# A change to a kernel

A Trainium2 kernel in Tile for eight cores. Each change is traced through the code before it is run; then its result is given, and at the end why.

## The inputs

From the reference program:

~~~python
kernel_name = 'mk_rec_standalone_d1_rec_r8_a6d737'
~~~

The reference program's inputs, by name, type and shape, before any split over the cores:

~~~text
r_x: bfloat16 [1024, 50, 300]
r_label_embedding: bfloat16 [1024, 200, 300]
L0_rec_w1: bfloat16 [300, 8]
L0_rec_b1: bfloat16 [8]
L0_rec_w2: bfloat16 [8, 1]
L0_rec_w3: bfloat16 [300, 8]
L0_rec_b3: bfloat16 [8]
L0_rec_w4: bfloat16 [8, 1]
L0_rec_w5: bfloat16 [600, 300]
L0_rec_b5: bfloat16 [300]
L0_rec_w6: bfloat16 [300, 300]
L0_rec_b6: bfloat16 [300]
L0_rec_w7: bfloat16 [44850, 300]
L0_rec_b7: bfloat16 [300]
L0_rec_w8: bfloat16 [600, 300]
L0_rec_b8: bfloat16 [300]
L0_rec_v: bfloat16 [300, 4]
~~~

## The kernel

This version passes the check below.

~~~python
import numpy as np
import ml_dtypes
import concourse.bass as bass
from concourse import mybir
from concourse.masks import make_identity
dt = mybir.dt
BF = dt.bfloat16
F32 = dt.float32
OP = mybir.AluOpType
AF = mybir.ActivationFunctionType
AX = mybir.AxisListType
S8 = ("core_a", "core_b", "hbm")
GROUPS = [list(range(8))]
E = 300
T, R = 6, 8
PAD = -4294967295.0
SPLIT = [(4, 12)] * 7 + [(5, 5)]
PIECES = ((0, 4), (4, 7), (7, 8))
def input_shard_spec():
    return {"r_x": (S8, None, None), "r_label_embedding": (S8, None, None)}
def _tables():
    blocks = []
    for jb in range(38):
        lo, hi = 1 + R * jb, min(R * jb + R, 299)
        j0 = min(lo, 292)
        for ib in range(50):
            i0 = T * ib
            if i0 >= hi:
                continue
            blocks.append((i0, j0, lo, hi))
    assert len(blocks) <= 1024
    idx = np.zeros((8, 128, 4 + T), np.int32)
    msk = np.zeros((8, 128, T, R), np.float32)
    for n in range(1024):
        c, p = n % 8, n // 8
        i0, j0, lo, hi = blocks[n] if n < len(blocks) else (0, 1, 1, 0)
        idx[c, p, 0], idx[c, p, 1], idx[c, p, 8], idx[c, p, 9] = i0, j0, E + i0, E + j0
        for a in range(T):
            i = i0 + a
            idx[c, p, 2 + a] = i * (599 - i) // 2 + j0 - i - 1
            for t in range(R):
                j = j0 + t
                if lo <= j <= hi and i < j:
                    msk[c, p, a, t] = 1.0
    assert idx.min() >= 0 and idx[:, :, 2:8].max() + R <= 44850
    return idx, msk
def kernel(tc, ins, outs):
    nc = tc.nc
    x, lab, w7 = ins["r_x"], ins["r_label_embedding"], ins["L0_rec_w7"]
    W = {k: ins["L0_rec_" + k] for k in ("w1", "b1", "w2", "w3", "b3", "w4", "w5", "b5", "w6", "b6", "b7", "w8", "b8", "v")}
    idx_np, msk_np = _tables()
    idx_d = nc.inline_tensor(idx_np, name="pair_idx")
    msk_d = nc.inline_tensor(msk_np, name="pair_msk")
    cst = np.zeros((128, 128 + 128), np.float32)
    for p in range(128):
        cst[p, (p % 16) * 8:(p % 16) * 8 + 8] = 1.0
        cst[p, 128 + (p % 8) * 16 + p // 8] = 1.0
    cst_d = nc.inline_tensor(cst.astype(ml_dtypes.bfloat16), name="sel_cst")
    bm_np = np.zeros((100, 2), np.float32)
    bm_np[:50, 0] = 1.0
    bm_np[50:, 1] = 1.0
    bm_d = nc.inline_tensor(bm_np, name="half_msk")
    hdr = [nc.dram_tensor(f"h_all{q}", [2, E, 256], BF) for q in range(2)]
    with (
        tc.sbuf_pool(name="const", bufs=1) as cp,
        tc.sbuf_pool(name="work", bufs=2) as wk,
        tc.psum_pool(name="ps", bufs=1) as pp,
    ):
        mine = [cp.tile([16, hi - lo, 200], BF, name=f"mine{lo}") for lo, hi in PIECES]
        every = [nc.dram_tensor(f"res_all{lo}", [8, hi - lo, 16, 200], BF) for lo, hi in PIECES]
        frs = [cp.tile([128, E], BF, name=f"fr{s}") for s in range(8)]
        with (
            tc.collective(
                replica_groups=GROUPS,
                shared_outs=[h[:, :, :] for h in hdr] + [f[:] for f in frs] + [e[:, :, :, :] for e in every],
                sems=10 + len(PIECES),
            ) as cc,
        ):
            _body(tc, nc, cc, cp, wk, pp, x, lab, w7, W, idx_d, msk_d, cst_d, bm_d, hdr, mine, every, frs, outs)
def _body(tc, nc, cc, cp, wk, pp, x, lab, w7, W, idx_d, msk_d, cst_d, bm_d, hdr, mine, every, frs, outs):
    V, A, G, P, SP = nc.vector, nc.scalar, nc.gpsimd, nc.tensor, nc.sync
    big = lambda nm: wk.tile([128, 25, E], BF, name=nm, tag="big", bufs=4)
    def psum(shape, dtype, nm, tag="mm", bufs=3):
        return pp.tile(shape, dtype, name=nm, tag=tag, bufs=bufs)
    xq = []
    def load_x(q, parts):
        xt = big(f"xt{q}")[0:100, 0:16, :]
        for lo, hi in parts:
            d = SP.dma_start(out=xt[:, lo:hi, :], in_=x[32 * q + 2 * lo:32 * q + 2 * hi].rearrange("(g t) n e -> (t n) g e", t=2))
        xq.append(xt)
        return d
    w13 = cp.tile([100, 2, 3, 8], BF, name="w13")
    w24 = cp.tile([8, 2], BF, name="w24")
    b13 = cp.tile([8, 2], BF, name="b13")
    it = cp.tile([128, 4 + T], dt.int32, name="it")
    with nc.allow_non_contiguous_dma(reason="small weights"):
        for h, (a, b) in enumerate((("w1", "w2"), ("w3", "w4"))):
            A.dma_start(out=w13[:, h], in_=W[a][:, :].rearrange("(c p) t -> p c t", p=100))
        A.dma_start(out=w24[:, 0:1], in_=W["w2"][:, :])
        load_x(0, ((0, 8), (8, 16)))
        SP.dma_start(out=w24[:, 1:2], in_=W["w4"][:, :])
        load_x(1, ((0, 16),))
        pid = G.partition_id()
        G.dma_start(out=it[:], in_=idx_d[bass.ds(pid, 1), :, :].rearrange("a p n -> (a p) n"))
        for h in range(2):
            G.dma_start(out=b13[:, h:h + 1], in_=W["b1" if h == 0 else "b3"][:].rearrange("(t o) -> t o", o=1))
    w5 = cp.tile([100, 6 * E + 28], BF, name="w5")
    SP.dma_start(out=w5[:, 0:6 * E].rearrange("p (c e) -> p c e", c=6), in_=W["w5"][:, :].rearrange("(c p) e -> p c e", p=100))
    load_x(2, ((0, 16),))
    load_x(3, ((0, 16),))
    bm = cp.tile([100, 2], F32, name="bm")
    SP.dma_start(out=bm[:], in_=bm_d[:, :])
    br = cp.tile([9, 100], BF, name="br")
    for k, b in enumerate(("b5", "b6", "b7")):
        SP.dma_start(out=br[3 * k:3 * k + 3, :], in_=W[b][:].rearrange("(c e) -> c e", c=3))
    mk = cp.tile([128, T, R], F32, name="mk")
    pid2 = SP.partition_id()
    SP.dma_start(out=mk[:], in_=msk_d[bass.ds(pid2, 1), :, :, :].rearrange("a p n m -> (a p) n m"))
    cs = cp.tile([128, 256], BF, name="cs")
    SP.dma_start(out=cs[:], in_=cst_d[:, :])
    b8 = cp.tile([1, E], BF, name="b8")
    SP.dma_start(out=b8[:], in_=W["b8"][:].rearrange("(o e) -> o e", o=1))
    w6 = cp.tile([100, 3, E], BF, name="w6")
    SP.dma_start(out=w6[:], in_=W["w6"][:, :].rearrange("(c p) e -> p c e", p=100))
    w8 = cp.tile([100, 6, E], BF, name="w8")
    SP.dma_start(out=w8[:], in_=W["w8"][:, :].rearrange("(c p) e -> p c e", p=100))
    sel = cs[:, 0:128]
    gat = cs[:, 128:256].rearrange("p (g b) -> p g b", g=8)
    lts = []
    st = {}
    def load_label(s_, gate):
        lt = big(f"lt{s_}")
        for lo, hi in ((0, 13), (13, 25)):
            d = SP.dma_start(out=lt[:, lo:hi, :], in_=lab[16 * s_:16 * (s_ + 1), :, :].rearrange("b (g k) u -> (b g) k u", g=8)[:, lo:hi, :])
            if lo == 0:
                tc.add_manual_dep(d.ins, gate.ins.name, mybir.DependencyInfo(mybir.DependencyClass.Sync, mybir.DependencyReason.DATA), reason="keep the DMA queues short for the exchanges")
        lts.append(lt)
    with tc.manual_schedule():
        warm = cp.tile([128, 512], BF, name="warm")
        V.memset(warm[:], 0.0)
        ones = cp.tile([1, 128], BF, name="ones")
        V.memset(ones[:], 1.0)
        ident = cp.tile([128, 128], BF, name="ident")
        make_identity(nc, ident[:])
        idf = cp.tile([100, 100], F32, name="idf")
        make_identity(nc, idf[:])
        V.memset(w5[:, 6 * E:], 0.0)
        xTs = [cp.tile([100, 828], BF, name=f"xT{k}") for k in range(6)]
        for xT in xTs:
            V.memset(xT[:, 800:], 0.0)
        tl = cp.tile([1, 8], F32, name="tl")
        A.activation(tl[:], ones[0:1, 0:8], AF.Exp)
        pw_ = psum([128, 512], F32, "pwarm", "acc", 2)
        def busy(n):
            for _ in range(n):
                P.matmul(pw_[:], lhsT=warm[:, 0:128], rhs=warm[:], start=True, stop=True)
        busy(9)
        pbds = [cp.tile([100, 4, 288], BF, name=f"pbd{q}") for q in range(2)]
        for q in range(2):
            G.memset(pbds[q][:], 0.0)
        vi = cp.tile([128, T * 4], BF, name="vi")
        vj = cp.tile([128, R * 4], BF, name="vj")
        off = lambda k: bass.IndirectOffsetOnAxis(ap=it[:, k:k + 1], axis=0)
        G.indirect_dma_start(out=vi[:], out_offset=None, in_=W["v"][:, :], in_offset=off(0))
        G.indirect_dma_start(out=vj[:], out_offset=None, in_=W["v"][:, :], in_offset=off(1))
        wt = [cp.tile([128, R, E], BF, name=f"wt{a}") for a in range(T)]
        def load_w7(a):
            st["w7", a] = G.indirect_dma_start(out=wt[a][:].rearrange("p r e -> p (r e)"), out_offset=None, in_=w7[:, :], in_offset=off(2 + a))
        for a in range(5):
            load_w7(a)
        gp = cp.tile([128, T, R, 4], F32, name="gp")
        vj4 = vj[:].rearrange("p (r c) -> p r c", c=4)
        for a in range(T):
            G.tensor_tensor(out=gp[:, a], in0=vj4, in1=vi[:, None, a * 4:(a + 1) * 4].to_broadcast([128, R, 4]), op=OP.mult)
        sela = cp.tile([128, 128, 8], BF, name="sela")
        G.tensor_copy(sela[:], ident[:, :, None].to_broadcast([128, 128, 8]))
        gg = cp.tile([128, T, R], F32, name="gg")
        def pair_g():
            V.tensor_reduce(out=gg[:], in_=gp[:], axis=AX.X, op=OP.add)
            V.tensor_tensor(out=gg[:], in0=gg[:], in1=mk[:], op=OP.mult)
        todo = {0: [], 1: [], 2: []}
        for a_ in range(T):
            for t_ in range(R):
                todo[2 if t_ == 6 else 1 if t_ == 4 else 0].append((a_, t_))
        def scale(eng, n):
            for _ in range(min(n, len(todo[eng]))):
                a, t = todo[eng].pop(0)
                o, sc = wt[a][:, t, :], gg[:, a, t:t + 1]
                if eng == 2:
                    G.tensor_scalar(o, o, sc, None, op0=OP.mult)
                elif eng == 1:
                    A.activation(o, o, AF.Copy, scale=sc)
                else:
                    V.tensor_scalar(o, o, sc, None, op0=OP.mult)
        wab = cp.tile([100, 3, 2, 2], BF, name="wab")
        bz = cp.tile([64, 1], F32, name="bz")
        bT = cp.tile([100, 9], F32, name="bT")
        def score_weights():
            pm = psum([128, 512], F32, "pm")
            wT = cp.tile([8, 2, E], BF, name="wT")
            for h in range(2):
                pw = psum([8, 3, 100], BF, "pw")
                for c in range(3):
                    P.transpose(pw[:, c, :], w13[:, h, c, :], ident[0:100, 0:100])
                V.tensor_copy(wT[:, h, :].rearrange("t (c e) -> t c e", c=3), pw[:])
            for h in range(2):
                for c in range(3):
                    P.matmul(pm[0:100, h * 3 + c:h * 3 + c + 1], lhsT=wT[:, h, c * 100:(c + 1) * 100], rhs=w24[:, h:h + 1], start=True, stop=True)
            pmv = pm[0:100, 0:6].rearrange("p (h c) -> p c h", c=3)
            V.tensor_copy(wab[:, :, :, 0], pmv)
            V.tensor_tensor(out=wab[:, :, :, 1], in0=pmv, in1=wab[:, :, :, 0], op=OP.subtract)
        def score_bias():
            b13x = cp.tile([8, 2, 2, 32], BF, name="b13x")
            V.memset(b13x[:], 0.0)
            for h in range(2):
                V.tensor_copy(b13x[:, h, h, :], b13[:, h:h + 1].to_broadcast([8, 32]))
            pm = psum([64, 1], F32, "pmb")
            for h in range(2):
                P.matmul(pm[:], lhsT=b13x[:, h].rearrange("t a b -> t (a b)"), rhs=w24[:, h:h + 1], start=(h == 0), stop=(h == 1))
            V.tensor_copy(bz[:], pm[:])
        def bias_T():
            pbt = psum([100, 9], BF, "pbt")
            P.transpose(pbt[:], br[:], ident[0:9, 0:9])
            V.tensor_copy(bT[:], pbt[:])
        def tr(u):
            q, hf = u // 2, u % 2
            for c in range(3):
                pt = psum([100, 8, 100], BF, "pt", "res", 1) if c == 2 else psum([100, 8, 100], BF, "pt", "tp", 2)
                if c == 2:
                    busy(1)
                for g in range(8):
                    P.transpose(pt[:, g, :], xq[q][:, 8 * hf + g, c * 100:(c + 1) * 100], ident[0:100, 0:100])
                xT = xTs[3 * hf + c][:, 0:800].rearrange("p (g m) -> p g m", g=8)
                if c == 1 and hf == 0:
                    V.tensor_copy(xT, pt[:])
                else:
                    A.copy(xT, pt[:])
        def score(u):
            if u % 4 == 0:
                st["sc", u // 4] = psum([128, 32, 2, 2], F32, "sc")
            sc = st["sc", u // 4]
            for g in range(8):
                for c in range(3):
                    P.matmul(sc[:, 8 * (u % 4) + g], lhsT=xTs[3 * (u % 2) + c][:, g * 100:g * 100 + 128], rhs=wab[:, c].rearrange("p h l -> p (h l)"), start=(c == 0), stop=(c == 2))
        def mask_ops(q):
            xu = xq[q].bitcast(dt.uint16)
            if q % 2 == 0:
                st["am", q // 2] = wk.tile([100, 32], F32, name="am")
                st["zz", q // 2] = wk.tile([100, 2, 2, 32], F32, name="zz")
            am, zz = st["am", q // 2], st["zz", q // 2]
            mm = wk.tile([100, 16, 284], dt.uint16, name="mm", tag="prod")
            flat = mm[:].rearrange("p g n -> p (g n)")
            m1, m2, m3, m4 = [flat[:, 16 * o:16 * (o + n)].rearrange("p (g n) -> p g n", g=16) for o, n in ((0, 150), (150, 76), (226, 38), (264, 20))]
            V.tensor_tensor(out=m1, in0=xu[:, :, 0:150], in1=xu[:, :, 150:300], op=OP.bitwise_or)
            yield
            V.tensor_tensor(out=m2, in0=m1[:, :, 0:76], in1=m1[:, :, 74:150], op=OP.bitwise_or)
            yield
            V.tensor_tensor(out=m3, in0=m2[:, :, 0:38], in1=m2[:, :, 38:76], op=OP.bitwise_or)
            yield
            V.tensor_tensor(out=m4, in0=m3[:, :, 0:20], in1=m3[:, :, 18:38], op=OP.bitwise_or)
            yield
            V.tensor_scalar(m4, m4, 0x7FFF, None, op0=OP.bitwise_and)
            yield
            V.tensor_reduce(out=am[:, 16 * (q % 2):16 * (q % 2) + 16], in_=m4, axis=AX.X, op=OP.max)
            yield
            if q % 2 == 1:
                V.tensor_scalar(zz[:, 1], am[:, None, :].to_broadcast([100, 2, 32]), 0.0, PAD, op0=OP.is_equal, op1=OP.mult)
            yield
        def step(gen, n=1):
            for _ in range(n):
                next(gen, None)
        def zsum(q):
            V.tensor_reduce(out=st["zz", q][:, 0].rearrange("p h g -> p g h"), in_=st["sc", q][0:100], axis=AX.X, op=OP.add)
        def z0(q):
            zz = st["zz", q]
            zt = psum([64, 2, 100], F32, "zt")
            for k in range(2):
                P.transpose(zt[:, k, :], zz[:, k].rearrange("p h g -> p (h g)"), idf[:])
            s = wk.tile([64, 100], F32, name="s")
            A.activation(s[:], zt[:, 0, :], AF.Exp, bias=bz[:])
            st["s", q] = s, zt
        def z1(q):
            s, zt = st["s", q]
            s2 = wk.tile([64, 2, 50], F32, name="s2")
            nm = wk.tile([64, 2], F32, name="nm")
            for t in range(2):
                V.tensor_tensor_reduce(out=s2[:, t], in0=zt[:, 1, 50 * t:50 * t + 50], in1=s[:, 50 * t:50 * t + 50], scale=-1.0, scalar=3.0e38, op0=OP.add, op1=OP.min, accum_out=nm[:, t:t + 1])
            pe = wk.tile([64, 2, 50], F32, name="pe")
            sm = wk.tile([64, 2], F32, name="sm")
            for t in range(2):
                A.activation(pe[:, t, :], s2[:, t], AF.Exp, scale=-1.0, bias=nm[:, t:t + 1], accum_out=sm[:, t:t + 1])
            st["pe", q] = pe, sm
        def z2(q):
            pe, sm = st["pe", q]
            rs = wk.tile([64, 2], F32, name="rs")
            V.reciprocal(rs[:], sm[:])
            pb = wk.tile([64, 2, 50], BF, name="pb")
            V.tensor_tensor(out=pb[:], in0=pe[:], in1=rs[:, :, None].to_broadcast([64, 2, 50]), op=OP.mult)
            st["pb", q] = pb
        def z3(q):
            pb = st["pb", q]
            ptr = psum([100, 2, 32], BF, "ptr")
            P.transpose(ptr[:].rearrange("p h g -> p (h g)"), pb[:].rearrange("p t n -> p (t n)"), ident[0:64, 0:64])
            pv = pbds[q][:].rearrange("p j (i x) -> p j i x", x=36)
            for t in range(2):
                V.tensor_scalar(pv[:, :, :, 2 * t:2 * t + 2], ptr[:].rearrange("p h (j i) -> p j i h", j=4), bm[:, t:t + 1], None, op0=OP.mult)
        def pool_q(q):
            pq = psum([128, E], F32, "pq", "acc", 2)
            for i in range(8):
                for j in range(4):
                    g = 8 * j + i
                    P.matmul(pq[32 * j:32 * j + 32, :], lhsT=pbds[q][:, j, 32 * i:32 * i + 32], rhs=xq[2 * q + g // 16][:, g % 16, :], start=(i == 0), stop=(i == 7), tile_position=(0, 32 * j), skip_group_check=True)
            qs = wk.tile([128, E], BF, name="qs")
            A.copy(qs[:], pq[:])
            st["qs", q] = qs
        def q_tr(q):
            qs = st["qs", q]
            pt = psum([100, 3, 128], BF, "qt")
            for c in range(3):
                P.transpose(pt[:, c, :], qs[:, c * 100:(c + 1) * 100], ident[:])
            qT = wk.tile([100, 2, 3, 64], BF, name="qT")
            pv = pt[:].rearrange("p c (b h) -> p h c b", h=2)
            V.tensor_copy(qT[:, 0], pv[:, 0])
            A.copy(qT[:, 1], pv[:, 1])
            st["qT", q] = qT
        hT = cp.tile([100, 3, 128], BF, name="hT")
        def dense_h(q):
            qT = st["qT", q]
            ph = psum([128, 3, 64], F32, "ph")
            for c in range(3):
                for k in range(6):
                    P.matmul(ph[:, c, :], lhsT=w5[:, k * E + c * 100:k * E + c * 100 + 128], rhs=qT[:, k // 3, k % 3, :], start=(k == 0), stop=(k == 5))
            hq = wk.tile([100, 2, 3, 32], BF, name="hq")
            V.tensor_tensor(out=hq[:].rearrange("p f c b -> p c f b"), in0=ph[0:100].rearrange("p c (f b) -> p c f b", f=2), in1=bT[:, 0:3, None, None].to_broadcast([100, 3, 2, 32]), op=OP.add)
            inc = cc.remote_dma_broadcast_einops(hdr[q][:, :, :].rearrange("f (c p) (r b) -> f c p r b", c=3, r=8), hq[:], remote_sem=cc.sems[q], repeat="R p f c b -> S f c p R b")
            cc.wait_inc(cc.sems[q], inc, acquire=[hdr[q][:, :, :]])
            A.copy(hT[:, :, 64 * q:64 * (q + 1)].rearrange("p c (f b) -> p f c b", f=2), hq[:])
        hab = {}
        def expand(k):
            src = hdr[k // 2][:, :, :].rearrange("f e n -> (f e) n")
            ha = cp.tile([128, T, 256], BF, name=f"ha{k}")
            hb = cp.tile([128, R, 256], BF, name=f"hb{k}")
            o = (8, 9) if k % 2 else (0, 1)
            st["ha", k] = G.indirect_dma_start(out=ha[:].rearrange("p t b -> p (t b)"), out_offset=None, in_=src, in_offset=off(o[0]))
            G.indirect_dma_start(out=hb[:].rearrange("p t b -> p (t b)"), out_offset=None, in_=src, in_offset=off(o[1]))
            hab[k] = ha, hb
        xas = {}
        def make_xa(s_, a):
            q, hf = s_ // 2, s_ % 2
            ha, hb = hab[q]
            xa = wk.tile([128, R, 128], BF, name="xa", bufs=8)
            bv = hb[:].rearrange("p t (r f b) -> p t r f b", r=8, f=2)[:, :, :, hf, :]
            av = ha[:].rearrange("p t (r f b) -> p t r f b", r=8, f=2)[:, :, :, hf, :]
            V.tensor_tensor(out=xa[:].rearrange("p t (r b) -> p t r b", r=8), in0=bv, in1=av[:, a:a + 1].to_broadcast([128, R, 8, 16]), op=OP.mult)
            xas[s_, a] = xa
        ms = [mask_ops(q) for q in range(4)]
        tr(0)
        tr(1)
        busy(1)
        score_weights()
        step(ms[0], 7)
        busy(2)
        score(0)
        busy(1)
        tr(2)
        step(ms[1], 2)
        score(1)
        busy(1)
        tr(3)
        step(ms[1], 5)
        score(2)
        busy(1)
        tr(4)
        step(ms[2], 1)
        score(3)
        zsum(0)
        busy(1)
        tr(5)
        score_bias()
        z0(0)
        step(ms[2], 1)
        z1(0)
        step(ms[2], 2)
        score(4)
        z2(0)
        busy(1)
        tr(6)
        step(ms[2], 3)
        bias_T()
        z3(0)
        score(5)
        busy(1)
        pool_q(0)
        step(ms[3], 1)
        busy(2)
        q_tr(0)
        step(ms[3], 1)
        busy(2)
        dense_h(0)
        expand(0)
        load_w7(5)
        expand(1)
        tr(7)
        step(ms[3], 5)
        pair_g()
        score(6)
        busy(1)
        score(7)
        scale(0, 4)
        zsum(1)
        busy(2)
        z0(1)
        scale(0, 3)
        z1(1)
        scale(0, 4)
        scale(1, 1)
        z2(1)
        busy(8)
        z3(1)
        scale(0, 6)
        scale(1, 2)
        busy(2)
        pool_q(1)
        scale(2, 4)
        busy(3)
        q_tr(1)
        scale(0, 6)
        scale(1, 1)
        busy(2)
        dense_h(1)
        make_xa(0, 0)
        make_xa(0, 1)
        scale(0, 3)
        make_xa(0, 2)
        scale(0, 4)
        make_xa(0, 3)
        scale(0, 6)
        scale(2, 2)
        scale(1, 2)
        expand(2)
        expand(3)
        def cross_mm(s_, a):
            if a == 0:
                st["pf", s_] = psum([128, E], F32, "pf", "acc", 2)
            for t in range(R):
                P.matmul(st["pf", s_][:], lhsT=xas[s_, a][:, t, :], rhs=wt[a][:, t, :], start=(a == 0 and t == 0), stop=(a == T - 1 and t == R - 1))
        def send_f(s_):
            fs = wk.tile([128, E], BF, name="fs")
            A.copy(fs[:], st["pf", s_][:])
            sem = cc.sems[2 + s_]
            inc = cc.remote_dma_broadcast_einops(frs[s_][:], fs[:], remote_sem=sem, rearrange="R (S b) e -> S (R b) e")
            cc.wait_inc(sem, inc, acquire=[frs[s_][:]])
        base = cp.tile([128, E], BF, name="base")
        def make_base():
            f6 = cp.tile([100, 3, 128], BF, name="f6")
            pf6 = psum([100, 3, 128], F32, "pf6")
            for c in range(3):
                for k in range(3):
                    P.matmul(pf6[:, c, :], lhsT=w6[:, k, c * 100:(c + 1) * 100], rhs=hT[:, k, :], start=(k == 0), stop=(k == 2))
            V.tensor_tensor(out=f6[:], in0=pf6[:], in1=bT[:, 3:6, None].to_broadcast([100, 3, 128]), op=OP.add)
            bTb = cp.tile([100, 3], BF, name="bTb")
            V.tensor_copy(bTb[:], bT[:, 6:9])
            pbo = psum([1, E], F32, "pbo")
            for c in range(3):
                P.matmul(pbo[:], lhsT=bTb[:, c:c + 1], rhs=w8[:, 3 + c, :], start=(c == 0), stop=(c == 2))
            bo = cp.tile([1, E], BF, name="bo")
            V.tensor_tensor(out=bo[:], in0=pbo[:], in1=b8[:], op=OP.add)
            st["base"] = f6, bo
        def make_base2():
            f6, bo = st["base"]
            pb = psum([128, E], F32, "pbase")
            for c in range(3):
                P.matmul(pb[:], lhsT=f6[:, c, :], rhs=w8[:, c, :], start=(c == 0), stop=False)
            P.matmul(pb[:], lhsT=ones[:], rhs=bo[:], start=False, stop=True)
            A.copy(base[:], pb[:])
        def out8_a(s_):
            pT = psum([100, 3, 128], F32, "pT")
            for c in range(3):
                P.matmul(pT[:, c, :], lhsT=frs[s_][:, c * 100:(c + 1) * 100], rhs=sel, start=True, stop=True)
            f7 = wk.tile([100, 3, 128], BF, name="f7")
            st["f7i", s_] = A.copy(f7[:], pT[:])
            st["f7", s_] = f7
        def out8_b(s_):
            f7 = st["f7", s_]
            po = psum([128, E], F32, "po")
            P.matmul(po[:], lhsT=sela[:, 16 * s_:16 * s_ + 16, :].rearrange("p b g -> p (b g)"), rhs=base[:], start=True, stop=False)
            for c in range(3):
                P.matmul(po[:], lhsT=f7[:, c, :], rhs=w8[:, 3 + c, :], start=False, stop=(c == 2))
            ob = wk.tile([128, E], BF, name="ob")
            A.copy(ob[:], po[:])
            st["ob", s_] = ob
            st["rr", s_] = wk.tile([128, 25], F32, name="rr", bufs=4)
            st["prod", s_] = wk.tile([128, 16, E], BF, name="prod", tag="prod")
        def lab_pool(s_):
            lt, ob, prod = lts[s_], st["ob", s_], st["prod", s_]
            NA, NP = SPLIT[s_]
            for k in range(NA, NA + NP, 2):
                n = min(2, NA + NP - k)
                G.tensor_tensor(out=prod[:, k:k + n, :], in0=lt[:, k:k + n, :], in1=ob[:, None, :].to_broadcast([128, n, E]), op=OP.mult)
        def lab_mul(s_):
            lt, ob, prod = lts[s_], st["ob", s_], st["prod", s_]
            NA = SPLIT[s_][0]
            V.tensor_tensor(out=prod[:, 0:NA, :], in0=lt[:, 0:NA, :], in1=ob[:, None, :].to_broadcast([128, NA, E]), op=OP.mult)
        def lab_ttr(s_, lo, hi):
            lt, ob, rr = lts[s_], st["ob", s_], st["rr", s_]
            for k in range(25 - hi, 25 - lo):
                junk = wk.tile([128, E], BF, name="junk")
                V.tensor_tensor_reduce(out=junk[:], in0=lt[:, k, :], in1=ob[:], scale=1.0, scalar=0.0, op0=OP.mult, op1=OP.add, accum_out=rr[:, k:k + 1])
        def lab_acc(s_, lo, hi):
            prod, rr = st["prod", s_], st["rr", s_]
            for k in range(lo, hi):
                junk2 = wk.tile([128, E], BF, name="junk2")
                A.activation(junk2[:], prod[:, k, :], AF.Copy, accum_out=rr[:, k:k + 1])
        def finish_lab(s_):
            rb = wk.tile([128, 25], BF, name="rb")
            V.tensor_copy(rb[:], st["rr", s_][:])
            pres = psum([16, 200], F32, "pres", "res", 1)
            for g in range(8):
                P.matmul(pres[:, g * 25:(g + 1) * 25], lhsT=gat[:, g, :], rhs=rb[:], start=True, stop=True)
            for i, (lo, hi) in enumerate(PIECES):
                if lo <= s_ < hi:
                    A.copy(mine[i][:, s_ - lo, :], pres[:])
                if s_ == hi - 1:
                    sem = cc.sems[10 + i]
                    inc = cc.remote_dma_broadcast_einops(every[i][:, :, :, :], mine[i][:], remote_sem=sem, repeat="R p s f -> S R s p f")
                    cc.wait_inc(sem, inc, acquire=[every[i][:, :, :, :]])
                    SP.dma_start(out=outs[0][:, :].rearrange("(r s p) k -> r s (p k)", p=16, s=8)[:, lo:hi, :], in_=every[i][:, :, :, :].rearrange("r s p k -> r s (p k)"))
        make_xa(0, 4)
        make_xa(0, 5)
        load_label(0, st["ha", 0])
        load_label(1, st["ha", 2])
        for s_ in range(8):
            nx = s_ + 1 < 8
            for a in range(T):
                cross_mm(s_, a)
                if a == 0:
                    if s_ >= 3:
                        finish_lab(s_ - 3)
                    if s_ >= 2:
                        lab_ttr(s_ - 2, 6, 9)
                        lab_acc(s_ - 2, 4, 10)
                if nx and a < 4:
                    for k in ((0, 1), (2,), (3,), (4,))[a]:
                        make_xa(s_ + 1, k)
                if a == 3 and s_ == 0:
                    make_base()
                if a == 5 and s_ == 0:
                    make_base2()
                if a == 2 and s_ >= 1:
                    out8_a(s_ - 1)
                    if s_ + 1 < 8:
                        load_label(s_ + 1, st["f7i", s_ - 1])
                    if s_ >= 2:
                        lab_acc(s_ - 2, 10, 13)
                if a == 3 and s_ >= 1:
                    out8_b(s_ - 1)
                    if s_ >= 2:
                        lab_acc(s_ - 2, 13, 16)
                    lab_mul(s_ - 1)
                    lab_pool(s_ - 1)
                    lab_ttr(s_ - 1, 0, 1)
                if a == 4 and nx:
                    make_xa(s_ + 1, 5)
                if a == 4 and s_ >= 1:
                    lab_ttr(s_ - 1, 1, 6)
                    lab_acc(s_ - 1, 0, 4)
            send_f(s_)
        finish_lab(5)
        lab_ttr(6, 6, 9)
        lab_acc(6, 4, 8)
        out8_a(7)
        lab_acc(6, 8, 10)
        out8_b(7)
        lab_mul(7)
        lab_pool(7)
        lab_ttr(7, 0, 15)
        lab_acc(6, 10, 16)
        finish_lab(6)
        lab_acc(7, 0, 10)
        finish_lab(7)
~~~

## The check

Each version is built for the chip and then run in the instruction-level simulator with its race detector on. The run must end, and the outputs must be finite and agree with the reference within bounds. A version can fail by a data race, a semaphore race, a deadlock, NaN or inf, wrong values, a read of memory that it has not written, or a refusal by the build. The simulator fills memory that was never written with NaN and refuses most reads of bytes that still belong to an earlier tile. Tile gives a tile its slot at its first write; tiles of one tag take their slots in the order in which the code first writes them, while other ready work may be reordered; a deadlock over slots is found when the kernel is built. The race detector takes semaphore waits and drains, with what follows from them, as order. Queue order serves between TensorE's matmuls and transposes, except in the row-tile case below; on another engine it does not order a compute instruction's write after an earlier compute instruction's read, whatever the distance. It also counts as data races, when nothing orders them, two engines on one PSUM bank and 32-partition quadrant, reads included; two matmuls from different row tiles of one tiling mode into one bank and quadrant; and two Pool instructions in which different Q7 cores both read or both write the same 16 partitions, the cores being counted from each operand's start partition. A wait on an engine's compute instruction covers its earlier compute instructions. Most reads of SBUF or PSUM bytes last written under another tensor's name are refused, padding included.

## Change 1, to the kernel above

~~~diff
--- before.py
+++ after.py
@@ -14,7 +14,7 @@
 E = 300
 T, R = 6, 8
 PAD = -4294967295.0
-SPLIT = [(4, 12)] * 7 + [(5, 5)]
+SPLIT = [(4, 12)] * 5 + [(4, 10), (5, 6), (6, 6)]
 PIECES = ((0, 4), (4, 7), (7, 8))
 def input_shard_spec():
     return {"r_x": (S8, None, None), "r_label_embedding": (S8, None, None)}
@@ -120,12 +120,14 @@
     SP.dma_start(out=cs[:], in_=cst_d[:, :])
     b8 = cp.tile([1, E], BF, name="b8")
     SP.dma_start(out=b8[:], in_=W["b8"][:].rearrange("(o e) -> o e", o=1))
-    w6 = cp.tile([100, 3, E], BF, name="w6")
-    SP.dma_start(out=w6[:], in_=W["w6"][:, :].rearrange("(c p) e -> p c e", p=100))
-    w8 = cp.tile([100, 6, E], BF, name="w8")
-    SP.dma_start(out=w8[:], in_=W["w8"][:, :].rearrange("(c p) e -> p c e", p=100))
     sel = cs[:, 0:128]
     gat = cs[:, 128:256].rearrange("p (g b) -> p g b", g=8)
+    w6 = cp.tile([100, 3, E], BF, name="w6")
+    w8 = cp.tile([100, 6, E], BF, name="w8")
+    def load_late():
+        d = SP.dma_start(out=w6[:], in_=W["w6"][:, :].rearrange("(c p) e -> p c e", p=100))
+        tc.add_manual_dep(d.ins, st["ha", 0].ins.name, mybir.DependencyInfo(mybir.DependencyClass.Sync, mybir.DependencyReason.DATA), reason="keep the DMA queues short for the exchanges")
+        SP.dma_start(out=w8[:], in_=W["w8"][:, :].rearrange("(c p) e -> p c e", p=100))
     lts = []
     st = {}
     def load_label(s_, gate):
@@ -166,7 +168,7 @@
         wt = [cp.tile([128, R, E], BF, name=f"wt{a}") for a in range(T)]
         def load_w7(a):
             st["w7", a] = G.indirect_dma_start(out=wt[a][:].rearrange("p r e -> p (r e)"), out_offset=None, in_=w7[:, :], in_offset=off(2 + a))
-        for a in range(5):
+        for a in range(3):
             load_w7(a)
         gp = cp.tile([128, T, R, 4], F32, name="gp")
         vj4 = vj[:].rearrange("p (r c) -> p r c", c=4)
@@ -181,7 +183,7 @@
         todo = {0: [], 1: [], 2: []}
         for a_ in range(T):
             for t_ in range(R):
-                todo[2 if t_ == 6 else 1 if t_ == 4 else 0].append((a_, t_))
+                todo[2 if t_ == 6 else 1 if t_ in (3, 4) else 0].append((a_, t_))
         def scale(eng, n):
             for _ in range(min(n, len(todo[eng]))):
                 a, t = todo[eng].pop(0)
@@ -225,7 +227,7 @@
         def tr(u):
             q, hf = u // 2, u % 2
             for c in range(3):
-                pt = psum([100, 8, 100], BF, "pt", "res", 1) if c == 2 else psum([100, 8, 100], BF, "pt", "tp", 2)
+                pt = psum([100, 8, 100], BF, "pt", *(("tp", 2), ("res", 1), ("tp", 2), ("acc", 2))[(3 * u + c) % 4])
                 if c == 2:
                     busy(1)
                 for g in range(8):
@@ -251,8 +253,9 @@
             mm = wk.tile([100, 16, 284], dt.uint16, name="mm", tag="prod")
             flat = mm[:].rearrange("p g n -> p (g n)")
             m1, m2, m3, m4 = [flat[:, 16 * o:16 * (o + n)].rearrange("p (g n) -> p g n", g=16) for o, n in ((0, 150), (150, 76), (226, 38), (264, 20))]
-            V.tensor_tensor(out=m1, in0=xu[:, :, 0:150], in1=xu[:, :, 150:300], op=OP.bitwise_or)
-            yield
+            for g in (slice(0, 8), slice(8, 16)):
+                V.tensor_tensor(out=m1[:, g], in0=xu[:, g, 0:150], in1=xu[:, g, 150:300], op=OP.bitwise_or)
+                yield
             V.tensor_tensor(out=m2, in0=m1[:, :, 0:76], in1=m1[:, :, 74:150], op=OP.bitwise_or)
             yield
             V.tensor_tensor(out=m3, in0=m2[:, :, 0:38], in1=m2[:, :, 38:76], op=OP.bitwise_or)
@@ -355,27 +358,29 @@
             xas[s_, a] = xa
         ms = [mask_ops(q) for q in range(4)]
         tr(0)
+        step(ms[0], 1)
         tr(1)
-        busy(1)
         score_weights()
-        step(ms[0], 7)
         busy(2)
         score(0)
         busy(1)
+        step(ms[0], 1)
         tr(2)
-        step(ms[1], 2)
+        step(ms[0], 2)
         score(1)
         busy(1)
         tr(3)
-        step(ms[1], 5)
+        step(ms[0], 4)
         score(2)
         busy(1)
+        step(ms[1], 1)
         tr(4)
-        step(ms[2], 1)
+        step(ms[1], 3)
         score(3)
+        busy(1)
+        tr(5)
+        step(ms[1], 4)
         zsum(0)
-        busy(1)
-        tr(5)
         score_bias()
         z0(0)
         step(ms[2], 1)
@@ -385,60 +390,36 @@
         z2(0)
         busy(1)
         tr(6)
-        step(ms[2], 3)
+        step(ms[2], 2)
         bias_T()
         z3(0)
+        pool_q(0)
+        step(ms[2], 1)
         score(5)
         busy(1)
-        pool_q(0)
-        step(ms[3], 1)
-        busy(2)
         q_tr(0)
-        step(ms[3], 1)
+        step(ms[2], 2)
         busy(2)
         dense_h(0)
         expand(0)
-        load_w7(5)
+        for a in range(3, T):
+            load_w7(a)
         expand(1)
         tr(7)
-        step(ms[3], 5)
         pair_g()
+        step(ms[3], 8)
         score(6)
         busy(1)
         score(7)
-        scale(0, 4)
         zsum(1)
+        scale(0, 5)
         busy(2)
         z0(1)
-        scale(0, 3)
         z1(1)
-        scale(0, 4)
-        scale(1, 1)
-        z2(1)
-        busy(8)
-        z3(1)
-        scale(0, 6)
-        scale(1, 2)
-        busy(2)
-        pool_q(1)
-        scale(2, 4)
-        busy(3)
-        q_tr(1)
-        scale(0, 6)
-        scale(1, 1)
-        busy(2)
-        dense_h(1)
-        make_xa(0, 0)
-        make_xa(0, 1)
-        scale(0, 3)
-        make_xa(0, 2)
-        scale(0, 4)
-        make_xa(0, 3)
-        scale(0, 6)
-        scale(2, 2)
-        scale(1, 2)
-        expand(2)
-        expand(3)
+        scale(0, 10)
+        scale(1, 6)
+        scale(2, 3)
+        busy(10)
         def cross_mm(s_, a):
             if a == 0:
                 st["pf", s_] = psum([128, E], F32, "pf", "acc", 2)
@@ -525,26 +506,62 @@
                     inc = cc.remote_dma_broadcast_einops(every[i][:, :, :, :], mine[i][:], remote_sem=sem, repeat="R p s f -> S R s p f")
                     cc.wait_inc(sem, inc, acquire=[every[i][:, :, :, :]])
                     SP.dma_start(out=outs[0][:, :].rearrange("(r s p) k -> r s (p k)", p=16, s=8)[:, lo:hi, :], in_=every[i][:, :, :, :].rearrange("r s p k -> r s (p k)"))
-        make_xa(0, 4)
-        make_xa(0, 5)
-        load_label(0, st["ha", 0])
-        load_label(1, st["ha", 2])
+        def at_0():
+            make_xa(0, 0)
+            make_xa(0, 1)
+        def at_00():
+            z2(1)
+            z3(1)
+            make_xa(0, 2)
+        def at_01():
+            pool_q(1)
+            scale(0, 5)
+            scale(1, 2)
+            make_xa(0, 3)
+        def at_02():
+            q_tr(1)
+            scale(0, 5)
+            scale(1, 2)
+            make_xa(0, 4)
+        def at_03():
+            dense_h(1)
+            scale(0, 5)
+            scale(1, 2)
+            scale(2, 3)
+            make_xa(0, 5)
+            expand(2)
+            expand(3)
+            load_late()
+            load_label(0, st["w7", 4])
+            load_label(1, st["ha", 2])
+        at_0()
+        hooks = {(0, 0): at_00, (0, 1): at_01, (0, 2): at_02, (0, 3): at_03}
         for s_ in range(8):
             nx = s_ + 1 < 8
             for a in range(T):
                 cross_mm(s_, a)
+                hooks.get((s_, a), lambda: None)()
                 if a == 0:
                     if s_ >= 3:
                         finish_lab(s_ - 3)
                     if s_ >= 2:
                         lab_ttr(s_ - 2, 6, 9)
                         lab_acc(s_ - 2, 4, 10)
-                if nx and a < 4:
+                if nx and s_ == 0:
+                    if a == 4:
+                        make_xa(1, 0)
+                    if a == 5:
+                        for k in range(1, 4):
+                            make_xa(1, k)
+                elif s_ == 1 and a == 0:
+                    make_xa(1, 4)
+                    make_xa(1, 5)
+                if nx and a < 4 and s_ > 0:
                     for k in ((0, 1), (2,), (3,), (4,))[a]:
                         make_xa(s_ + 1, k)
-                if a == 3 and s_ == 0:
+                if a == 5 and s_ == 0:
                     make_base()
-                if a == 5 and s_ == 0:
+                if a == 1 and s_ == 1:
                     make_base2()
                 if a == 2 and s_ >= 1:
                     out8_a(s_ - 1)
@@ -559,7 +576,7 @@
                     lab_mul(s_ - 1)
                     lab_pool(s_ - 1)
                     lab_ttr(s_ - 1, 0, 1)
-                if a == 4 and nx:
+                if a == 4 and nx and s_ > 0:
                     make_xa(s_ + 1, 5)
                 if a == 4 and s_ >= 1:
                     lab_ttr(s_ - 1, 1, 6)
~~~

### Trace

1. Hunks in order.
 - `SPLIT`: products per label step; touches `prod`, `lab_mul`, `lab_pool`.
 - `load_late`: moves the `w6` and `w8` loads later, gated on `st["ha", 0]`.
 - `range(3)`: only three early `wt` gathers; the others follow `expand(0)`.
 - `todo`: ScalarE takes t = 3 and 4.
 - `tr`: PSUM tags of `pt` rotate over `tp`, `res`, `tp`, `acc`.
 - `mask_ops`: the first OR is split in two, one more yield.
 - Main sequence reordered; `z2(1)`, `z3(1)`, `pool_q(1)`, `q_tr(1)`, `dense_h(1)` and the second half of the scaling move into hooks.
 - Loop: hooks after `cross_mm`, `make_xa` for s_ = 1 shifted, `make_base` at (0,5), `make_base2` at (1,1).

2. `SPLIT`. Who writes and reads `prod`? `lab_mul` writes 0..NA-1 and `lab_pool` writes NA..NA+NP-1. For s = 0..4, (4,12) gives 0..15. For s = 5, (4,10): `range(4, 14, 2)` gives 4..13, so 0..13 are written. For s = 6, (5,6): 5..10, so 0..10. For s = 7, (6,6): 0..11.
 Readers: `lab_acc` in the loop runs (0,4), (4,10), (10,13), (13,16). `lab_ttr` with (0,1), (1,6), (6,9) gives k = 24, 19..23, 16..18. So `lab_acc` covers 0..15 for every s from 0 to 5.
 At s_ = 7, a = 3, `lab_acc(s_ - 2, 13, 16)` is `lab_acc(5, 13, 16)`. It reads `prod[:, 13, :]`, which is written, then 14 and 15, which no instruction wrote for s = 5.

3. Could a changed call close that gap? The last hunk ends at `lab_ttr(s_ - 1, 1, 6)`, and the tail after it is not in the diff. The tail has `lab_acc(6, 4, 8)`, `(6, 8, 10)` and `(6, 10, 16)`; for s = 6 only 0..10 are written, so 11..15 are read unwritten. For s = 7, `lab_ttr(7, 0, 15)` is k = 10..24 and `lab_acc(7, 0, 10)` is 0..9, so that step is consistent. The fault is in s = 5 and s = 6.

4. What do those bytes hold? Tag `prod` has the pool's 2 buffers, shared by `mm` (16 x 284 uint16) and `prod` (16 x 300 bf16). With in-order first writes, the tile of s = 5 takes a slot used before, with planes 14 and 15 last written by an earlier `prod` tile such as that of s = 3. The bytes 14*600..16*600 of the partition were never written under the new tile, so the read is of another tile's data. Under the check this is refused, whatever the schedule.

5. Does the build stop earlier over PSUM slots? Tags: `mm` 3, `acc` 2, `tp` 2, `res` 1, which is 8 banks. `pw_` holds one `acc` slot until `busy(10)`. `pt` at index 3 takes the other and is freed by its copy before the next `acc` tile; the same holds for `pq` of q = 0. `pf` of s = 0 is written after `busy(10)`; `pq` of q = 1 at (0,1) takes the slot that `pw_` left. `A.copy(qs[:], pq[:])` frees it, and `pf` of s = 1 comes after. No cycle.
 `mm` tag: `sc` of group 0 is freed by `zsum(0)` before `zt`; `sc` of group 1 is freed by `zsum(1)` before `z0(1)`. At most two or three are live. Closed.

6. Generators: eight yields. `ms[0]`: 1+1+2+4. `ms[1]`: 1+3+4. `ms[2]`: 1+2+2+1+2. `ms[3]`: 8. `zz[:, 1]` of q = 0 is written by the last step of `ms[1]`, before `z0(0)`; that of q = 1 precedes `z0(1)`. The halves of `m1` are both written before `m2` reads them. Closed.

7. Late loads. `st["ha", 0]` and `st["w7", 4]` are set by `expand(0)` and `range(3, T)` before `at_03`. `w6` and `w8` are loaded at (0,3), and `make_base` reads them at (0,5), after `dense_h(1)` filled `hT`. `base` is made at (1,1), before `out8_b(0)` at (1,3). Closed.

8. `xa` has 8 buffers. Six tiles for s = 0, then `make_xa(1, 0)` at (0,4) and three more at (0,5), when earlier ones are released; 4 and 5 come at (1,0), before `cross_mm(1, 4)`. No deadlock here.

9. Scaling order. Per a: VectorE has 5 entries, ScalarE 2, Pool 1. Before the loop: 15, 6 and 3, so a = 0..2 are complete. `at_01` does a = 3 on VectorE and ScalarE, `at_02` a = 4, `at_03` a = 5 and `scale(2, 3)`, which takes (3,6), (4,6), (5,6). But `cross_mm(s_, a)` precedes its hook, so `cross_mm(0, 3)` reads `wt[3][:, 6, :]` before the Pool scaling of (3,6) is written in program order. The product for s = 0 takes an unscaled row. That is a second fault: finite wrong values in core-local `pf` of s = 0. It stops nothing and would show only in the comparison at the end.

10. Ranking. The build has no visible refusal or slot cycle. The unscaled row at (0,3) is a certain value error but is met only when outputs are compared. The read of `prod` planes 14 and 15 in `lab_acc(5, 13, 16)` stops the run before that, and planes 11..15 of s = 6 follow. The forecast is a refused read of bytes that the new `prod` tile never wrote.

Verdict before the run: it reads memory that it has not written, or goes out of bounds (chance of passing: 2 in 100).

### Result

The version read memory that it had not written, or went out of bounds.

~~~text
concourse.bass_interp.WorkerFailure: Worker process crashed during simulation: 1 (exit code 1), 2 (exit code 1), 3 (exit code 1), 4 (exit code 1), 5 (exit code 1), 6 (exit code 1), 7 (exit code 1)
Worker 1 raised RuntimeError: Attempt to read data for sbuf tensor prod_1957 (id: 313) accessed memory that's potentially conflicting with
- prod_1650 (line 474, id: 237)
(The other workers' errors are in this exception's `raised`, and on stderr.)
~~~

## Trying a fix

Steps 2 to 4 found it: `prod_1957` is likely the tile of s = 5 and `prod_1650` that of s = 3. Reader bounds must follow `SPLIT`: `lab_ttr` must take planes 14..15, and 11..15 for s = 6. Step 9's late row (3, 6) is mended too.

~~~diff
--- before.py
+++ after.py
@@ -518,4 +518,5 @@
             scale(0, 5)
             scale(1, 2)
+            scale(2, 1)
             make_xa(0, 3)
         def at_02():
@@ -528,5 +529,5 @@
             scale(0, 5)
             scale(1, 2)
-            scale(2, 3)
+            scale(2, 2)
             make_xa(0, 5)
             expand(2)
@@ -546,5 +547,5 @@
                         finish_lab(s_ - 3)
                     if s_ >= 2:
-                        lab_ttr(s_ - 2, 6, 9)
+                        lab_ttr(s_ - 2, 6, 25 - sum(SPLIT[s_ - 2]))
                         lab_acc(s_ - 2, 4, 10)
                 if nx and s_ == 0:
@@ -573,5 +574,5 @@
                     out8_b(s_ - 1)
                     if s_ >= 2:
-                        lab_acc(s_ - 2, 13, 16)
+                        lab_acc(s_ - 2, 13, sum(SPLIT[s_ - 2]))
                     lab_mul(s_ - 1)
                     lab_pool(s_ - 1)
@@ -584,5 +585,5 @@
             send_f(s_)
         finish_lab(5)
-        lab_ttr(6, 6, 9)
+        lab_ttr(6, 6, 14)
         lab_acc(6, 4, 8)
         out8_a(7)
@@ -592,5 +593,5 @@
         lab_pool(7)
         lab_ttr(7, 0, 15)
-        lab_acc(6, 10, 16)
+        lab_acc(6, 10, 11)
         finish_lab(6)
         lab_acc(7, 0, 10)
~~~

For s = 5, `lab_acc` takes 0..13 and `lab_ttr` 14..24; for s = 6 the ranges are 0..10 and 11..24. Every column of `rr` is written once, before its `finish_lab`. Pool scales (3, 6) in `at_01`, ahead of `cross_mm(0, 3)`, and the other two rows in `at_03`, so all six are scaled. No slot is added. The remaining risk is a fault in the reordered front part that the refused read hid. Chance of passing: 85 in 100.

The patched version passed the check.

The run confirms that the six edits together pass; the patched version was not run on a chip. It cures the refused read: each remaining `prod` read has its write, and `SPLIT` stays as changed. VectorE takes over the seven dropped columns. The `scale(2, 1)` hunk was not tested alone. Still open, but harmless: for s = 7, `lab_pool` writes planes 10 and 11, which `lab_acc(7, 0, 10)` leaves unread.

## Why change 1 failed

The rule, from the check: most reads of bytes that still belong to an earlier tile are refused. In the first kernel (4,12) filled all 16 planes for s = 0 to 6, so the literal reader bounds were safe.

A second rule, by the code alone: a matmul takes the row as program order left it, so each row of `wt[a]` has to be scaled before `cross_mm(0, a)`. In the first kernel `scale(2, 4)` covered (3,6) ahead of the loop.

A chip would be harmed by the code's own arithmetic: an older label step's products would be summed into `rr`.

The trace in hindsight. The forecast of the trace was right. Step 2 decided it by its count of planes, and step 4 by the two-slot tag that makes the stale bytes another tile's.

The run reached simulation, which settles the slot questions of steps 5 and 8: the build found no deadlock.

The second fault in step 9 is real by the code, but its effect on the outputs was not run, since the refused read came with it and the patched version mends both. Step 4's "such as that of s = 3" is likely, since the message gives no label step.

To carry over. When a table of per-step sizes changes, recount for each step which planes the writers fill and which the readers with literal bounds take, the unchanged tail calls included.
